# Inverse spectral transform, attention with normalization, and feed-forward on selected rows

A Trainium2 kernel in raw Bass, and a series of changes to it. Each change is traced through the code, then its result is given.

The kernel runs three stages, each with one instruction stream per engine, and orders the engines by explicit semaphores. Stage 1 scales spectral coefficients on the vector engine, multiplies them on the tensor engine into eight PSUM banks, and the scalar engine copies the results out and stores them to `spec`. Stage 2 pipelines 64 blocks through numbered slots: an inverse DFT, attention and normalization, while GPSIMD packs the rows that pass a mask into `recs` by indirect DMA and keeps their count. Stage 3 takes 1024 records a step, up to 16 steps, through a six-layer network in five PSUM banks, where scalar and vector engines form high and low parts of each activation of the first five layers. It then rounds `ps_y`, builds a one-hot update in `oc`, and GPSIMD scatters `oc` to the output rows listed in `dest`.

## The inputs

The reference program's inputs, by name, type and shape:

~~~text
x: float32 [64, 256, 257, 2]
L0_tok_sqrt_eig: float32 [1, 256, 257]
L0_tok_pct: float32 [257, 256, 256]
L0_attn_K: float32 [512, 512]
L0_attn_temperature: float32 [1]
L0_attn_bias: float32 [1]
L0_ffn_W: float32 [7, 160, 160]
L0_ffn_b: float32 [7, 160]
~~~

## The kernel

This version passes the check below. Parts that the changes do not touch are left out, as marked.

~~~python
from contextlib import ExitStack
import numpy as np
import concourse.bass as bass
from concourse import mybir
F32 = mybir.dt.float32
F32R = mybir.dt.float32r
U32 = mybir.dt.uint32
ACT = mybir.ActivationFunctionType
ALU = mybir.AluOpType
AX_X = mybir.AxisListType.X
P = 128
NB, NLAT, MMAX, NLON = 64, 256, 257, 512
TILES = NLAT // P
CH = NLON // P
EPS = 1e-5
GM = 8
GROUPS = (MMAX - 1) // GM
RING1 = 4
ROW = 40
OUT_LO, OUT_W = 128, 32
FAR = 1048576.0
HALF = NLON // 2
MID = 5
WCOLS = 3 * P + 224
TJ = 8
MAGIC = 12582912.0
def wait(eng, sem, value):
    if isinstance(value, int) and value <= 0:
        return
    eng.wait_ge(sem, value)
def stage1_spectrum(nc, ctx0, xs_in, pct_in, se_in, spec, recs):
    with ExitStack() as ctx:
        def sb(name, shape, dt=F32):
            return ctx.enter_context(nc.sbuf_tensor(name, shape, dt))
        def sem(name):
            return ctx.enter_context(nc.semaphore(name))
# ... lines 37 to 40 left out
        stage = sb("stage", [P, 2, GM, NLAT])
        rec0 = sb("rec0", [P, 32, ROW])
        bank = [ctx.enter_context(nc.psum_tensor(f"s1b{i}", [P, 2, NLAT], F32)) for i in range(8)]
        se_loaded = sem("se_loaded")
# ... lines 45 to 52 left out
        @block.sync
        def _(sp):
            def load(g, b):
                sp.dma_start(xg[:, b], xs_in[:, bass.ds(g * GM * 2, GM * 2), :]).then_inc(loaded[b], 16)
                sp.dma_start(pg[:, b], pct_in[:, bass.ds(g * GM * 2, GM * 2), :]).then_inc(loaded[b], 16)
            sp.dma_start(se[:, :], se_in).then_inc(se_loaded, 16)
            for b in range(RING1):
                load(b, b)
            with nc.sync.Fori(RING1, GROUPS - RING1 + 1, RING1) as g0:
                for b in range(RING1):
                    sp.wait_ge(summed, g0 + (b - RING1 + 1))
                    load(g0 + b, b)
            sp.wait_ge(summed, GROUPS - RING1 + 1)
            sp.dma_start(xg[:, 0, 0:2], xs_in[:, GROUPS * GM * 2:, :]).then_inc(loaded[0], 16)
            sp.dma_start(pg[:, 0, 0:2], pct_in[:, GROUPS * GM * 2:, :]).then_inc(loaded[0], 16)
        @block.vector
        def _(dve):
            def scale(g, b):
                wait(dve, summed, g - 1)
                nc.vector.tensor_tensor(
                    cg[:, b % 2], xg[:, b], se_view(g), ALU.mult).then_inc(scaled, 1)
            def se_view(g):
                v = se[:, bass.ds(g * GM * 2, GM * 2)]
                return v.unsqueeze(2).to_broadcast([P, GM * 2, P])
            nc.vector.memset(rec0[:, :, 1:ROW], 0.0).then_inc(rec_filled, 1)
            nc.vector.memset(rec0[:, :, 0:1], FAR).then_inc(rec_filled, 1)
            dve.wait_ge(se_loaded, 16)
            for b in range(RING1):
                dve.wait_ge(loaded[b], 32)
                scale(b, b)
            with nc.vector.Fori(RING1, GROUPS - RING1 + 1, RING1) as g0:
                for b in range(RING1):
                    dve.wait_ge(loaded[b], g0 * (32 // RING1) + 32)
                    scale(g0 + b, b)
            dve.wait_ge(loaded[0], 32 * (GROUPS // RING1 + 1))
            dve.wait_ge(summed, GROUPS - 1)
            nc.vector.tensor_tensor(
                cg[:, 0, 0:2], xg[:, 0, 0:2],
                se[:, GROUPS * GM * 2:].unsqueeze(2).to_broadcast([P, 2, P]), ALU.mult).then_inc(scaled, 1)
        @block.tensor
        def _(pe):
            def multiply(g, b):
                pe.wait_ge(scaled, g + 1)
                wait(pe, copied, (g - 1) * 4)
                for m in range(GM):
                    for h in range(2):
                        last = nc.tensor.matmul(bank[(b % 2) * 4 + m // 2][:, m % 2, :],
                                                cg[:, b % 2, m * 2 + h, :], pg[:, b, m * 2 + h, :],
                                                start=(h == 0), stop=(h == 1))
                last.then_inc(summed, 1)
            for b in range(RING1):
                multiply(b, b)
            with nc.tensor.Fori(RING1, GROUPS - RING1 + 1, RING1) as g0:
                for b in range(RING1):
                    multiply(g0 + b, b)
            pe.wait_ge(scaled, GROUPS + 1)
            pe.wait_ge(copied, (GROUPS - 1) * 4)
            for h in range(2):
                last = nc.tensor.matmul(bank[0][:, 0, :], cg[:, 0, h, :], pg[:, 0, h, :],
                                        start=(h == 0), stop=(h == 1))
            last.then_inc(summed, 1)
        @block.scalar
        def _(act):
            def copy_out(g, b):
                act.wait_ge(summed, g + 1)
                if isinstance(g, int):
                    wait(act, stored[b % 2], 32 * (g // 2))
                else:
                    act.wait_ge(stored[b % 2], g * 16 - 16 * (b % 2))
                for j in range(4):
                    nc.scalar.copy(stage[:, b % 2, 2 * j:2 * j + 2, :],
                                   bank[(b % 2) * 4 + j][:, :, :]).then_inc(copied, 1)
                act.wait_ge(copied, g * 4 + 4)
                for c in range(2):
                    act.dma_start(spec[:, bass.ds(g * GM + c * NLAT, GM), :],
                                  stage[c * NB:(c + 1) * NB, b % 2]).then_inc(stored[b % 2], 16)
            for b in range(RING1):
                copy_out(b, b)
            with nc.scalar.Fori(RING1, GROUPS - RING1 + 1, RING1) as g0:
                for b in range(RING1):
                    copy_out(g0 + b, b)
            act.wait_ge(summed, GROUPS + 1)
            act.wait_ge(stored[0], 32 * (GROUPS // 2))
            nc.scalar.copy(stage[:, 0, 0, :], bank[0][:, 0, :]).then_inc(copied, 1)
            act.wait_ge(copied, GROUPS * 4 + 1)
            act.dma_start(spec[:, NLAT, :], stage[0:NB, 0, 0, :]).then_inc(stored[0], 16)
            act.wait_ge(stored[0], 32 * (GROUPS // 2) + 16)
            act.wait_ge(stored[1], 32 * (GROUPS // 2))
        @block.gpsimd
        def _(pool):
            pool.wait_ge(rec_filled, 2)
            view = recs.rearrange("(p q r) w -> p q r w", p=P, r=32)
            for q in range(4):
                pool.dma_start(view[:, q], rec0[:, :, :]).then_inc(rec_stored, 16)
            pool.wait_ge(rec_stored, 64)
def stage2_blocks(nc, ctx0, K_in, temp_in, bias_in, dft_in, band_in, weight16_in, row_in, tri_in, ident_in,
                  spec, recs, out, count_i):
    with ExitStack() as ctx:
        def sb(name, shape, dt=F32):
            return ctx.enter_context(nc.sbuf_tensor(name, shape, dt))
        def sem(name):
            return ctx.enter_context(nc.semaphore(name))
# ... lines 155 to 185 left out
        v4 = sb("v4", [P, 2, TILES * 4])
        rec = sb("rec", [P, 4, TILES, ROW])
        bn1 = sb("bn1", [P, TILES, 6])
        bn2 = sb("bn2", [P, TILES, 6])
# ... lines 190 to 208 left out
        ps_dft = [ctx.enter_context(nc.psum_tensor(f"ps_dft{i}", [P, NLON], F32)) for i in range(2)]
        ps_kx = [ctx.enter_context(nc.psum_tensor(f"ps_kx{i}", [P, NLON], F32)) for i in range(2)]
        ps_av = [ctx.enter_context(nc.psum_tensor(f"ps_av{i}", [P, NLON], F32)) for i in range(2)]
        ps_l = ctx.enter_context(nc.psum_tensor("ps_l", [P, TILES, NLAT], F32))
        ps_pT = ctx.enter_context(nc.psum_tensor("ps_pT", [P, TILES, NLAT], F32))
# ... lines 214 to 249 left out
        dve_wb = sem("dve_wb")
        dve_v4 = sem("dve_v4")
        pool_l = sem("pool_l")
        pool_nmx = sem("pool_nmx")
        pool_ve = sem("pool_ve")
        pool_rstd1 = sem("pool_rstd1")
        pool_rstd2 = sem("pool_rstd2")
        pool_sc2 = sem("pool_sc2")
        pool_above = sem("pool_above")
        pool_mask = sem("pool_mask")
        pool_idx = sem("pool_idx")
        pool_rec = sem("pool_rec")
        rec_sent = [sem(f"rec_sent{i}") for i in range(4)]
        cnt_stored = sem("cnt_stored")
        block = ctx.enter_context(nc.Block())
        CONSTS = 11
        FIRST, LAST = -2, NB + 2
        LOOP = (3, NB - 5)
        def settled(eng):
            eng.nop(nofuse=True)
        def slots(eng, slot):
            for i in range(FIRST, LOOP[0]):
                slot(i, i % 4, lambda n: 0 <= n < NB)
            with eng.Fori(LOOP[0], LOOP[1] - 3, 4) as i0:
                for u in range(4):
                    slot(i0 + u, (LOOP[0] + u) % 4, lambda n: True)
            for i in range(LOOP[1], LAST + 1):
                slot(i, i % 4, lambda n: 0 <= n < NB)
        @block.sync
        def _(sp):
            for dst, src in ((dft[:, :, :], dft_in), (Kf[:, :, :], K_in), (band[:, :, :], band_in),
                             (w16[:, :], weight16_in), (tri[:, :], tri_in), (ident[:, :], ident_in),
                             (temp[:, :], temp_in.to_broadcast([P, 1])), (bias[:, :], bias_in.to_broadcast([P, 1])),
                             (rows[:, :], row_in)):
                sp.dma_start(dst, src).then_inc(const_loaded, 16)
            def load(n, k):
                sp.dma_start(xt[:, k].rearrange("p (h q) w -> p h (q w)", h=2),
                             spec[n].rearrange("(h p q) w -> p h (q w)", h=2, q=2)).then_inc(x_loaded[k], 16)
            for n in range(4):
                load(n, n)
            def slot(i, k, has):
                if has(i + 6):
                    sp.wait_ge(pe_dft, (i + 2) * 2 + 2)
                    load(i + 6, (k + 2) % 4)
                if has(i - 2):
                    sp.wait_ge(act_out, (i - 2) * 2 + 2)
                    sp.dma_start(out[i - 2].rearrange("(t p) w -> p t w", p=P),
                                 o[:, k % 2]).then_inc(out_stored[k % 2], 16)
            for i in range(FIRST, LOOP[0]):
                slot(i, i % 4, lambda n: 0 <= n < NB)
            with nc.sync.Fori(LOOP[0], LOOP[1] - 7, 4) as i0:
                for u in range(4):
                    slot(i0 + u, (LOOP[0] + u) % 4, lambda n: True)
            for i in range(LOOP[1] - 4, LAST + 1):
                slot(i, i % 4, lambda n: 0 <= n < NB)
            sp.wait_ge(out_stored[0], 16 * NB // 2)
            sp.wait_ge(out_stored[1], 16 * NB // 2)
        @block.tensor
        def _(pe):
            def product3(out_ap, pairs):
                n = len(pairs)
                for j, (whi, wlo, mhi, mlo) in enumerate(pairs):
                    nc.tensor.matmul(out_ap, whi, mhi, start=(j == 0), stop=False)
                    nc.tensor.matmul(out_ap, whi, mlo, start=False, stop=False)
                    last = nc.tensor.matmul(out_ap, wlo, mhi, start=False, stop=(j == n - 1))
                return last
            def keys(i, k):
                pe.wait_ge(dve_xTlo, i * 2 + 2)
                pe.wait_ge(act_xThi, i * 2 + 2)
                for b in range(2):
                    for e in (2 * b, 2 * b + 1):
                        last = product3(ps_kx[b][:, (e % 2) * NLAT:(e % 2 + 1) * NLAT],
                                        [(Khi[:, d, e * P:(e + 1) * P], Klo[:, d, e * P:(e + 1) * P],
                                          xThi[:, k % 2, d, :], xTlo[:, k % 2, d, :]) for d in range(CH)])
                    last.then_inc(pe_key, 1)
            def probs_T(n):
                pe.wait_ge(act_exp, n * 2 + 2)
                wait(pe, dve_pTlo, n)
                for t in range(TILES):
                    for s in range(TILES):
                        last = nc.tensor.transpose(ps_pT[:, s, t * P:(t + 1) * P],
                                                   pr[:, t, s * P:(s + 1) * P], ident[:, :])
                last.then_inc(pe_pT, 1)
            def inverse_dft(n, k):
                pe.wait_ge(x_loaded[k], n * 4 + (16 - 4 * k))
                for t in range(TILES):
                    wait(pe, dve_h, (n - 1) * 4 + 2 * t + 2)
                    for q in range(2):
                        for c in range(2):
                            last = nc.tensor.matmul(ps_dft[t][:, q * HALF:(q + 1) * HALF],
                                                    xt[:, k, c * 2 + q, t * P:(t + 1) * P],
                                                    dft[:, c * 2 + q, :], start=(c == 0), stop=(c == 1))
                    last.then_inc(pe_dft, 1)
            def attend(n, k):
                pe.wait_ge(act_pThi, n + 1)
                pe.wait_ge(dve_pTlo, n + 1)
                pe.wait_ge(act_xnhi, n + 1)
                pe.wait_ge(dve_xnlo, n + 1)
                for t in range(TILES):
                    wait(pe, dve_h2, (n - 1) * 2 + t + 1)
                    product3(ps_av[t][:, :],
                             [(pThi[:, s, t * P:(t + 1) * P], pTlo[:, s, t * P:(t + 1) * P],
                               xnhi[:, k, s, :], xnlo[:, k, s, :]) for s in range(TILES)]).then_inc(pe_av, 1)
            def rank(n, k):
                pe.wait_ge(pool_mask, n * 4 + 4)
                pe.wait_ge(act_tanh, n + 2 if not isinstance(n, int) else min(n + 2, NB))
                nc.tensor.matmul(ps_l[:, 0, 0:3], tri[:, :], mask3[:, k % 2, :], start=True, stop=False)
                nc.tensor.matmul(ps_l[:, 0, 0:3], ones[:, :], acc3[:, k % 2, :],
                                 start=False, stop=True).then_inc(pe_rank, 1)
            def x_T(n, k):
                pe.wait_ge(dve_xn, n * 2 + 2)
                wait(pe, dve_keylo, n * 2)
                wait(pe, act_keyhi, n * 2)
                for t in range(TILES):
                    for d in range(CH):
                        last = nc.tensor.transpose(ps_kx[t][:, d * P:(d + 1) * P],
                                                   xn[:, k % 2, t, d * P:(d + 1) * P], ident[:, :])
                    last.then_inc(pe_xT, 1)
            def logits(i, k):
                pe.wait_ge(dve_keylo, i * 2 + 2)
                pe.wait_ge(act_keyhi, i * 2 + 2)
                wait(pe, act_tanh, i)
                wait(pe, act_pos, i - 1)
                for t in range(TILES):
                    last = product3(ps_l[:, t, :],
                                    [(keyhi[:, e, t * P:(t + 1) * P], keylo[:, e, t * P:(t + 1) * P],
                                      xThi[:, k % 2, e, :], xTlo[:, k % 2, e, :]) for e in range(CH)])
                last.then_inc(pe_logit, 1)
# ... lines 378 to 461 left out
        def _(dve):
            def slot(i, k, has):
# ... lines 464 to 512 left out
                if has(i - 2):
# ... lines 514 to 521 left out
                    dve.wait_ge(dve_x2, n * 2 + 2)
                    wait(dve, dve_v4, n)
                    for t in range(TILES):
                        last = nc.vector.scalar_tensor_tensor(out=wb[:, t, :], in0=x2[:, r2, t, 64:128], scalar=0.5,
# ... lines 526 to 528 left out
                    nc.vector.tensor_reduce(v4[:, r2, :], wb[:, :, :].rearrange("p t (g w) -> p (t g) w", w=16),
                                            AX_X, ALU.max).then_inc(dve_v4, 1)
                if has(i + 2):
                    n, r4 = i + 2, (k + 2) % 4
# ... lines 533 to 568 left out
            slots(nc.vector, slot)
        @block.gpsimd
        def _(pool):
            def slot(i, k, has):
                if has(i - 1):
                    pool.wait_ge(act_tanh, i)
                    wait(pool, act_exp, (i - 1) * 2)
                    nc.gpsimd.tensor_tensor(lg[:, :, :], th[:, :, :], band[:, :, :], ALU.add).then_inc(pool_l, 1)
                    pool.wait_ge(dve_max, i * 2)
                    settled(pool)
                    nc.gpsimd.tensor_scalar(nmx[:, :], mx[:, :], -1.0, None, ALU.mult).then_inc(pool_nmx, 1)
                if has(i - 2):
                    n, r2 = i - 2, k % 2
                    pool.wait_ge(dve_mv2, n * 2 + 2)
                    settled(pool)
                    nc.gpsimd.tensor_scalar(ve[:, 1, :], mv2[:, r2, :, 1], EPS, None, ALU.add).then_inc(pool_ve, 1)
                    pool.wait_ge(pool_ve, n + 1 + (min(n + 4, NB) if isinstance(n, int) else n + 4))
                    nc.gpsimd.tensor_tensor(rstd2[:, r2, :], ve[:, 1, :], mhalf[:, :], ALU.pow).then_inc(pool_rstd2, 1)
                    pool.wait_ge(pool_rstd2, n + 1)
                    wait(pool, act_out, (n - 1) * 2)
                    settled(pool)
                    nc.gpsimd.tensor_scalar(sc2[:, r2, :], rstd2[:, r2, :], 1.0, None, ALU.add).then_inc(pool_sc2, 1)
                    for t in range(TILES):
                        nc.gpsimd.tensor_scalar(sh2[:, r2, t:t + 1], mv2[:, r2, t, 0:1], rstd2[:, r2, t:t + 1], -1.0,
                                                ALU.mult, ALU.mult).then_inc(pool_sc2, 1)
                if has(i - 3):
                    n, r4, r2 = i - 3, (k + 1) % 4, (k + 1) % 2
                    if isinstance(n, int):
                        wait(pool, rec_sent[r4], 32 * (n // 4))
                    else:
                        pool.wait_ge(rec_sent[r4], n * 8 - 8 * r4)
                    pool.wait_ge(dve_v4, n + 1)
                    pool.wait_ge(act_pos, n + 1)
                    settled(pool)
                    nc.gpsimd.tensor_scalar(nom[:, :], mask3[:, r2, 0:2], -FAR, FAR, ALU.mult,
                                            ALU.add).then_inc(pool_idx, 1)
                    pool.wait_ge(pool_idx, n * 3 + 1)
                    nc.gpsimd.tensor_tensor(fidx[:, :], pos[:, r2, 0:2], nom[:, :], ALU.add).then_inc(pool_idx, 1)
                    pool.wait_ge(pool_idx, n * 3 + 2)
                    settled(pool)
                    nc.gpsimd.tensor_copy(idx[:, r4, :], fidx[:, :]).then_inc(pool_idx, 1)
                    nc.gpsimd.tensor_copy(rec[:, r4, :, 0], rows[:, :]).then_inc(pool_rec, 1)
                    nc.gpsimd.tensor_copy(rec[:, r4, :, 1:5],
                                          v4[:, r2, :].rearrange("p (t g) -> p t g", t=TILES)).then_inc(pool_rec, 1)
                    nc.gpsimd.tensor_copy(rec[:, r4, :, 5], x2[:, r2, :, 29]).then_inc(pool_rec, 1)
                    pool.wait_ge(act_out, n * 2 + 2)
                    settled(pool)
                    nc.gpsimd.tensor_copy(rec[:, r4, :, 8:ROW],
                                          o[:, r2, :, OUT_LO:OUT_LO + OUT_W]).then_inc(pool_rec, 1)
                    pool.wait_ge(pool_rec, n * 4 + 4)
                    pool.wait_ge(pool_idx, n * 3 + 3)
                    settled(pool)
                    nc.gpsimd.tensor_scalar(rows[:, :], rows[:, :], float(NLAT * 16), None, ALU.add)
                    for t in range(TILES):
                        nc.gpsimd.indirect_dma_start(
                            out=recs[:, :], out_offset=bass.IndirectOffsetOnAxis(ap=idx[:, r4, t:t + 1], axis=0),
                            in_=rec[:, r4, t, :], in_offset=None, bounds_check=NB * NLAT - 1,
                            oob_is_err=False).then_inc(rec_sent[r4], 16)
                if has(i - 2):
                    n, r2 = i - 2, k % 2
                    pool.wait_ge(dve_x2, n * 2 + 2)
                    settled(pool)
                    nc.gpsimd.tensor_scalar(above[:, :, :], x2[:, r2, :, 0:2], 0.5, None, ALU.is_ge).then_inc(pool_above, 1)
                    pool.wait_ge(pool_above, n + 1)
                    nc.gpsimd.tensor_tensor(mask3[:, r2, 0:2], above[:, :, 0], above[:, :, 1], ALU.mult).then_inc(pool_mask, 1)
                    nc.gpsimd.tensor_copy(acc3[:, r2, 0:1], acc3[:, 1 - r2, 2:3]).then_inc(pool_mask, 1)
                    pool.wait_ge(pool_mask, n * 4 + 2)
                    nc.gpsimd.tensor_tensor(acc3[:, r2, 1:2], acc3[:, r2, 0:1], mask3[:, r2, 0:1],
                                            ALU.add).then_inc(pool_mask, 1)
                    pool.wait_ge(pool_mask, n * 4 + 3)
                    nc.gpsimd.tensor_tensor(acc3[:, r2, 2:3], acc3[:, r2, 1:2], mask3[:, r2, 1:2],
                                            ALU.add).then_inc(pool_mask, 1)
                    if not isinstance(n, int) or n + 1 < NB:
                        pool.wait_ge(pool_mask, n * 4 + 4)
                if has(i + 2):
                    n, r4 = i + 2, (k + 2) % 4
                    pool.wait_ge(dve_mv1, n * 2 + 2)
                    settled(pool)
                    nc.gpsimd.tensor_scalar(ve[:, 0, :], mv1[:, r4, :, 1], EPS, None, ALU.add).then_inc(pool_ve, 1)
                    pool.wait_ge(pool_ve, (max(n - 3, 0) if isinstance(n, int) else n - 3) + n + 1)
                    wait(pool, dve_xn, (n - 3) * 2)
                    nc.gpsimd.tensor_tensor(rstd1[:, r4, :], ve[:, 0, :], mhalf[:, :], ALU.pow).then_inc(pool_rstd1, 1)
            pool.wait_ge(const_loaded, 16 * 9)
            pool.wait_ge(consts_set, 5)
            slots(nc.gpsimd, slot)
            for r in range(4):
                pool.wait_ge(rec_sent[r], 32 * (NB // 4))
            nc.gpsimd.tensor_copy(count_i[:, :], pos[:, (NB - 1) % 2, 2:3])
def stage3_ffn(nc, W1_in, Wm_in, W7_in, bias_in, sel_in, iota_in, ident_in, recs, out, count_i):
    with ExitStack() as ctx:
        def sb(name, shape, dt=F32):
            return ctx.enter_context(nc.sbuf_tensor(name, shape, dt))
        def sem(name):
            return ctx.enter_context(nc.semaphore(name))
        W1f = sb("W1f", [64, 6, P])
        W1h = sb("W1h", [64, 6, P], F32R)
        W1l = sb("W1l", [64, 6, P])
        W1 = sb("W1", [64, 6, P], F32R)
        Wf = sb("Wf", [P, MID, WCOLS])
        Whi = sb("Whi", [P, MID, WCOLS], F32R)
        Wlo = sb("Wlo", [P, MID, WCOLS], F32R)
        W7 = sb("W7", [P, 5])
        fb = sb("fb", [P, 13])
        sel = sb("sel", [64, 2])
        iota = sb("iota", [P, 16])
        ident = sb("ident3", [P, P])
        rt = sb("rt", [P, 2, TJ, ROW])
        n16 = sb("n16", [P, TJ, 4])
        oph = sb("oph", [P, TJ], F32R)
        feat = sb("feat", [P, TJ, 64])
        xin = sb("xin", [64, TJ * P], F32R)
        act_f = sb("act_f", [P, 2, 5, 512])
        act_hi = sb("act_hi", [P, 2, 5, 512], F32R)
        act_lo = sb("act_lo", [P, 2, 5, 512], F32R)
        res = sb("res", [P, 4, 2 * TJ])
        hot = sb("hot", [P, 2 * TJ, 16])
        oc = sb("oc", [P, TJ, OUT_W])
        dest = sb("dest", [P, TJ], U32)
        ps_main = [ctx.enter_context(nc.psum_tensor(f"ps_main{i}", [P, 512], F32)) for i in range(5)]
        ps_x = [ctx.enter_context(nc.psum_tensor(f"ps_x{i}", [P, 512], F32)) for i in range(2)]
        ps_y = ctx.enter_context(nc.psum_tensor("ps_y", [P, 2 * TJ], F32))
        w_loaded = sem("w_loaded")
        w_hi = sem("w_hi")
        w_lo = sem("w_lo")
        w1_lo = sem("w1_lo")
        feat_zero = sem("feat_zero")
        rec_loaded = [sem(f"rec_loaded{i}") for i in range(2)]
        rec_used = sem("rec_used")
        feat_part = sem("feat_part")
        feat_made = sem("feat_made")
        feat_T = sem("feat_T")
        xin_made = sem("xin_made")
        pe_layer = sem("pe_layer")
        act_relu = sem("act_relu")
        dve_relu = sem("dve_relu")
        dve_relo = sem("dve_relo")
        pe_y = sem("pe_y")
        dve_res = sem("dve_res")
        dve_hot = sem("dve_hot")
        scattered = sem("scattered")
        block = ctx.enter_context(nc.Block())
        LAYERS = MID + 1
        order = (0, 1, 2, 3, 4)
        def steps(eng, body):
            count = eng.value_load(count_i[0:1, 0:1], min_val=0, max_val=NB * NLAT)
            with eng.Fori(0, NB * NLAT // (TJ * P)) as s:
                with eng.If(count > s * (TJ * P)):
                    body(s)
        @block.sync
        def _(sp):
            for dst, src in ((W1f[:, :, :], W1_in), (Wf[:, :, :], Wm_in), (W7[:, :], W7_in), (fb[:, :], bias_in),
                             (sel[:, :], sel_in), (iota[:, :], iota_in), (ident[:, :], ident_in)):
                sp.dma_start(dst, src).then_inc(w_loaded, 16)
            def body(s):
                if True:
                    sp.wait_ge(rec_used, s)
                sp.dma_start(rt[:, 0], recs[bass.ds(s * (TJ * P), TJ * P), :]
                             .rearrange("(p j) w -> p j w", p=P)).then_inc(rec_loaded[0], 16)
            steps(nc.sync, body)
        @block.vector
        def _(dve):
            nc.vector.memset(feat[:, :, :], 0.0).then_inc(feat_zero, 1)
            dve.wait_ge(w_loaded, 16 * 7)
            dve.wait_ge(w_hi, 2)
            nc.vector.tensor_tensor(Wlo[:, :, :], Wf[:, :, :], Whi[:, :, :].bitcast(F32), ALU.subtract).then_inc(w_lo, 1)
            nc.vector.tensor_tensor(W1l[:, :, :], W1f[:, :, :], W1h[:, :, :].bitcast(F32), ALU.subtract).then_inc(w1_lo, 1)
            dve.wait_ge(w1_lo, 1)
            nc.vector.tensor_scalar(W1l[:, :, :], W1l[:, :, :], sel[:, 1:2], None, ALU.mult).then_inc(w1_lo, 1)
            dve.wait_ge(w1_lo, 2)
            nc.vector.scalar_tensor_tensor(
                out=W1[:, :, :].rearrange("p a b -> p (a b)"), in0=W1h[:, :, :].bitcast(F32).rearrange("p a b -> p (a b)"),
                scalar=sel[:, 0:1], in1=W1l[:, :, :].rearrange("p a b -> p (a b)"), op0=ALU.mult, op1=ALU.add).then_inc(w_lo, 1)
            dve.wait_ge(feat_zero, 1)
            def body(s):
                r = rt[:, 0]
                v = r[:, :, 1:5]
                dve.wait_ge(rec_loaded[0], s * 16 + 16)
                dve.wait_ge(feat_T, s)
                nc.vector.tensor_scalar(n16[:, :, :], v, 0.0, 16.0, ALU.is_gt, ALU.mult).then_inc(feat_part, 1)
                nc.vector.tensor_copy(oph[:, :], r[:, :, 5]).then_inc(feat_part, 1)
                dve.wait_ge(feat_part, s * 2 + 2)
                f4 = feat[:, :, :].rearrange("p j (q w) -> p j q w", q=2)
                for at in (0, 4):
                    nc.vector.tensor_tensor(f4[:, :, :, at:at + 2], n16[:, :, :].rearrange("p j (b q) -> p j q b", q=2),
                                            v.rearrange("p j (b q) -> p j q b", q=2), ALU.subtract).then_inc(feat_made, 1)
                high = oph[:, :].bitcast(F32).unsqueeze(2).to_broadcast([P, TJ, 2])
                for at in (2, 6):
                    nc.vector.tensor_copy(f4[:, :, :, at], high).then_inc(feat_made, 1)
                nc.vector.tensor_tensor(f4[:, :, :, 3], r[:, :, 5].unsqueeze(2).to_broadcast([P, TJ, 2]), high,
                                        ALU.subtract).then_inc(feat_made, 1)
                for L in range(LAYERS):
                    for i, g in enumerate(order):
                        done = s * (5 * LAYERS) + (5 * L + i + 1)
                        dve.wait_ge(pe_layer, done)
                        if L < LAYERS - 1:
                            dve.wait_ge(act_relu, s * (5 * MID) + (5 * L + i + 1))
                        col = (L if g < 4 else 6 + L)
                        nc.vector.tensor_scalar(act_f[:, L % 2, g], ps_main[g][:, :], fb[:, col:col + 1], 0.0,
                                                ALU.add, ALU.max).then_inc(dve_relu, 1)
                        if L < LAYERS - 1:
                            dve.wait_ge(dve_relu, done)
                            nc.vector.tensor_tensor(act_lo[:, L % 2, g], act_f[:, L % 2, g],
                                                    act_hi[:, L % 2, g].bitcast(F32), ALU.subtract).then_inc(dve_relo, 1)
                dve.wait_ge(pe_y, s + 1)
                nc.vector.tensor_scalar(res[:, 0], ps_y[:, :], fb[:, 12:13], -1.0, ALU.add, ALU.max).then_inc(dve_res, 1)
                dve.wait_ge(dve_res, s * 4 + 1)
                nc.vector.tensor_scalar(res[:, 1], res[:, 0], 16.0, MAGIC, ALU.min, ALU.add).then_inc(dve_res, 1)
                dve.wait_ge(dve_res, s * 4 + 2)
                nc.vector.tensor_scalar(res[:, 2], res[:, 1], -MAGIC, 0.0, ALU.add, ALU.max).then_inc(dve_res, 1)
                dve.wait_ge(dve_res, s * 4 + 3)
                nc.vector.tensor_scalar(res[:, 3], res[:, 2], 15.0, None, ALU.min).then_inc(dve_res, 1)
                dve.wait_ge(dve_res, s * 4 + 4)
                nc.vector.tensor_tensor(hot[:, :, :], iota[:, :].unsqueeze(1).to_broadcast([P, 2 * TJ, 16]),
                                        res[:, 3].unsqueeze(2).to_broadcast([P, 2 * TJ, 16]), ALU.is_equal).then_inc(dve_hot, 1)
                dve.wait_ge(dve_hot, s + 1)
                dve.wait_ge(scattered, s * (16 * TJ))
                for q in range(2):
                    nc.vector.scalar_tensor_tensor(out=oc[:, :, q * 16:(q + 1) * 16], in0=hot[:, q * TJ:(q + 1) * TJ],
                                                   scalar=2.0, in1=r[:, :, 8 + q * 16:24 + q * 16],
                                                   op0=ALU.mult, op1=ALU.add)
                nc.vector.tensor_copy(dest[:, :], r[:, :, 0]).then_inc(rec_used, 1)
            steps(nc.vector, body)
        @block.scalar
        def _(act):
            act.wait_ge(w_loaded, 16 * 7)
            nc.scalar.copy(Whi[:, :, :], Wf[:, :, :]).then_inc(w_hi, 1)
            nc.scalar.copy(W1h[:, :, :], W1f[:, :, :]).then_inc(w_hi, 1)
            def body(s):
                act.wait_ge(feat_T, s + 1)
                for a in range(2):
                    nc.scalar.copy(xin[:, a * 512:(a + 1) * 512], ps_x[a][0:64, :]).then_inc(xin_made, 1)
                for L in range(LAYERS - 1):
                    for i, g in enumerate(order):
                        act.wait_ge(pe_layer, s * (5 * LAYERS) + (5 * L + i + 1))
                        col = (L if g < 4 else 6 + L)
                        nc.scalar.activation(act_hi[:, L % 2, g], ps_main[g][:, :], ACT.Relu,
                                             bias=fb[:, col:col + 1]).then_inc(act_relu, 1)
            steps(nc.scalar, body)
        @block.tensor
        def _(pe):
            pe.wait_ge(w_loaded, 16 * 7)
            pe.wait_ge(w_lo, 2)
            def body(s):
                pe.wait_ge(feat_made, s * 5 + 5)
                pe.nop(nofuse=True)
                for j in range(TJ):
                    last = nc.tensor.transpose(ps_x[j // 4][0:64, (j % 4) * P:(j % 4 + 1) * P], feat[:, j, :], ident[:, :])
                last.then_inc(feat_T, 1)
                pe.wait_ge(xin_made, s * 2 + 2)
                pe.wait_ge(dve_relu, s * (5 * LAYERS))
                for g in range(4):
                    nc.tensor.matmul(ps_main[g][:, :], W1[:, g // 2, :], xin[:, (g % 2) * 512:(g % 2 + 1) * 512],
                                     start=True, stop=True).then_inc(pe_layer, 1)
                for g in range(4):
                    last = nc.tensor.matmul(ps_main[4][:, :], W1[:, 2 + g, :], xin[:, (g % 2) * 512:(g % 2 + 1) * 512],
                                            start=(g == 0), stop=(g == 3))
                last.then_inc(pe_layer, 1)
                for L in range(1, LAYERS):
                    src = (L - 1) % 2
                    def ready(i):
                        pe.wait_ge(dve_relo, s * (5 * MID) + (5 * (L - 1) + i + 1))
                    def product(out_ap, lo, hi, cols, g, start, stop):
                        w = L - 1
                        nc.tensor.matmul(out_ap, Whi[lo:hi, w, cols], act_hi[lo:hi, src, g], start=start, stop=False)
                        nc.tensor.matmul(out_ap, Whi[lo:hi, w, cols], act_lo[lo:hi, src, g], start=False, stop=False)
                        return nc.tensor.matmul(out_ap, Wlo[lo:hi, w, cols], act_hi[lo:hi, src, g], start=False, stop=stop)
                    def main(g):
                        ready(g)
                        product(ps_main[g][:, :], 0, P, slice(0, P), g, True, False)
                    def rest(g):
                        product(ps_main[g][:, :], 32 * g, 32 * g + 32, slice(P, 2 * P), 4, False, True).then_inc(pe_layer, 1)
                    main(0)
                    main(1)
                    main(2)
                    ready(4)
                    rest(0)
                    rest(1)
                    rest(2)
                    main(3)
                    rest(3)
                    for g in range(4):
                        at = 2 * P + 96 - 32 * g
                        product(ps_main[4][:, :], 0, P, slice(at, at + P), g, g == 0, False)
                    product(ps_main[4][:, :], 0, P, slice(2 * P + 224, 3 * P + 224), 4, False, True).then_inc(pe_layer, 1)
                pe.wait_ge(dve_relu, s * (5 * LAYERS) + 5 * LAYERS)
                pe.wait_ge(dve_res, s * 4)
                for q in range(2):
                    for j in range(TJ):
                        g = q * 2 + j // 4
                        c = slice((j % 4) * P, (j % 4 + 1) * P)
                        a = (LAYERS - 1) % 2
                        nc.tensor.matmul(ps_y[:, q * TJ + j:q * TJ + j + 1], act_f[:, a, g, c], W7[:, 0:1],
                                         start=True, stop=False)
                        last = nc.tensor.matmul(ps_y[:, q * TJ + j:q * TJ + j + 1], act_f[:, a, 4, c], W7[:, 1 + g:2 + g],
                                                start=False, stop=True)
                last.then_inc(pe_y, 1)
            steps(nc.tensor, body)
        @block.gpsimd
        def _(pool):
            out_rows = out.rearrange("n k (g w) -> (n k g) w", w=OUT_W)
            def body(s):
                pool.wait_ge(rec_used, s + 1)
                pool.nop(nofuse=True)
                for j in range(TJ):
                    nc.gpsimd.indirect_dma_start(
                        out=out_rows, out_offset=bass.IndirectOffsetOnAxis(ap=dest[:, j:j + 1], axis=0),
                        in_=oc[:, j, :], in_offset=None, bounds_check=NB * NLAT * (NLON // OUT_W) - 1,
                        oob_is_err=False).then_inc(scattered, 16)
                pool.wait_ge(scattered, s * (16 * TJ) + 16 * TJ)
                pool.nop(nofuse=True)
            steps(nc.gpsimd, body)
def build(nc, xs, pct, se, K, temp, bias, W1, Wm, W7, fb, dft, band, w16, row, tri, ident, sel, iota, out):
    ctx = ExitStack()
    with ctx:
        spec = nc.dram_tensor("spec", (NB, 2 * NLAT, NLAT), F32, kind="Internal").ap()
        recs = nc.dram_tensor("recs", (NB * NLAT, ROW), F32, kind="Internal").ap()
        count_i = ctx.enter_context(nc.sbuf_tensor("count_i", [P, 1], U32))
        stage1_spectrum(nc, ctx, xs, pct, se, spec, recs)
        stage2_blocks(nc, ctx, K, temp, bias, dft, band, w16, row, tri, ident, spec, recs, out, count_i)
        stage3_ffn(nc, W1, Wm, W7, fb, sel, iota, ident, recs, out, count_i)
def constants():
    p = np.arange(P)[:, None].astype(np.float64)
    j = np.arange(HALF)[None, :].astype(np.float64)
    dft = np.zeros((P, 4, HALF))
# ... lines 893 to 902 left out
    w16 = np.tile(16.0 - np.arange(16), 4)[None, :].repeat(P, 0)
# ... lines 904 to 913 left out
def ffn_layout(W, b):
    T = W.transpose(0, 2, 1)
    W1 = np.zeros((64, 6, P), W.dtype)
    for q in range(2):
        for r, d in enumerate((0, 1, 30, 30, 0, 1, 30)):
            W1[32 * q + r, q] = T[0, d, 0:P]
            for g in (2 * q, 2 * q + 1):
                W1[32 * q + r, 2 + g, 32 * g:32 * g + 32] = T[0, d, P:]
    Wm = np.zeros((P, MID, WCOLS), W.dtype)
    for w in range(MID):
        t = T[1 + w]
        Wm[:, w, 0:P] = t[0:P, 0:P]
# ... lines 926 to 938 left out
def kernel(**inputs):
# ... lines 940 to 942 left out
    x = np.asarray(inputs["x"])
    xs = x.reshape(NB, 2, P, MMAX, 2).transpose(2, 3, 1, 4, 0).reshape(P, MMAX * 2, P)
    pct = np.asarray(inputs["L0_tok_pct"]).reshape(MMAX, 2, P, NLAT).transpose(2, 0, 1, 3).reshape(P, MMAX * 2, NLAT)
    se = np.asarray(inputs["L0_tok_sqrt_eig"])[0].reshape(2, P, MMAX).transpose(1, 2, 0).reshape(P, MMAX * 2)
    K = np.asarray(inputs["L0_attn_K"]).reshape(CH, P, NLON).transpose(1, 0, 2)
# ... lines 948 to 952 left out
    for name, a in arrays.items():
        a = np.ascontiguousarray(a)
        sent[f"in_{name}_dram"] = a
        args.append(nc.dram_tensor(f"in_{name}_dram", a.shape, mybir.dt.from_np(a.dtype), kind="ExternalInput").ap())
    args.append(nc.dram_tensor("out_0_dram", (NB, NLAT, NLON), F32, kind="ExternalOutput").ap())
# ... lines 958 to 961 left out
~~~

## The check

Each version is built for the chip and then run in the instruction-level simulator with its race detector on. The run must end, and the outputs must be finite and agree with the reference within bounds. A version can fail by a data race (a PSUM bank conflict among them), a semaphore race, a deadlock, NaN or inf, wrong values, a read of memory that it has not written, or a refusal by the build. The simulator fills memory that was never written with NaN and refuses most reads of bytes that still belong to an earlier tile.

## Change 1, to the kernel above

~~~diff
--- before.py
+++ after.py
@@ -264,7 +264,7 @@
         block = ctx.enter_context(nc.Block())
         CONSTS = 11
         FIRST, LAST = -2, NB + 2
-        LOOP = (3, NB - 5)
+        LOOP = (7, NB - 5)
         def settled(eng):
             eng.nop(nofuse=True)
         def slots(eng, slot):
@@ -672,7 +672,7 @@
         sel = sb("sel", [64, 2])
         iota = sb("iota", [P, 16])
         ident = sb("ident3", [P, P])
-        rt = sb("rt", [P, 2, TJ, ROW])
+        rt = sb("rt", [P, 1, TJ, ROW])
         n16 = sb("n16", [P, TJ, 4])
         oph = sb("oph", [P, TJ], F32R)
         feat = sb("feat", [P, TJ, 64])
@@ -692,8 +692,9 @@
         w_lo = sem("w_lo")
         w1_lo = sem("w1_lo")
         feat_zero = sem("feat_zero")
-        rec_loaded = [sem(f"rec_loaded{i}") for i in range(2)]
+        rec_loaded = sem("rec_loaded")
         rec_used = sem("rec_used")
+        oc_free = sem("oc_free")
         feat_part = sem("feat_part")
         feat_made = sem("feat_made")
         feat_T = sem("feat_T")
@@ -720,14 +721,14 @@
                              (sel[:, :], sel_in), (iota[:, :], iota_in), (ident[:, :], ident_in)):
                 sp.dma_start(dst, src).then_inc(w_loaded, 16)
             def body(s):
-                if True:
-                    sp.wait_ge(rec_used, s)
+                sp.wait_ge(rec_used, s + 1)
                 sp.dma_start(rt[:, 0], recs[bass.ds(s * (TJ * P), TJ * P), :]
-                             .rearrange("(p j) w -> p j w", p=P)).then_inc(rec_loaded[0], 16)
+                             .rearrange("(p j) w -> p j w", p=P)).then_inc(rec_loaded, 16)
             steps(nc.sync, body)
         @block.vector
         def _(dve):
             nc.vector.memset(feat[:, :, :], 0.0).then_inc(feat_zero, 1)
+            nc.vector.memset(rt[:, 0], 0.0).then_inc(rec_used, 1)
             dve.wait_ge(w_loaded, 16 * 7)
             dve.wait_ge(w_hi, 2)
             nc.vector.tensor_tensor(Wlo[:, :, :], Wf[:, :, :], Whi[:, :, :].bitcast(F32), ALU.subtract).then_inc(w_lo, 1)
@@ -742,8 +743,7 @@
             def body(s):
                 r = rt[:, 0]
                 v = r[:, :, 1:5]
-                dve.wait_ge(rec_loaded[0], s * 16 + 16)
-                dve.wait_ge(feat_T, s)
+                dve.wait_ge(rec_loaded, s * 16 + 16)
                 nc.vector.tensor_scalar(n16[:, :, :], v, 0.0, 16.0, ALU.is_gt, ALU.mult).then_inc(feat_part, 1)
                 nc.vector.tensor_copy(oph[:, :], r[:, :, 5]).then_inc(feat_part, 1)
                 dve.wait_ge(feat_part, s * 2 + 2)
@@ -781,7 +781,7 @@
                 nc.vector.tensor_tensor(hot[:, :, :], iota[:, :].unsqueeze(1).to_broadcast([P, 2 * TJ, 16]),
                                         res[:, 3].unsqueeze(2).to_broadcast([P, 2 * TJ, 16]), ALU.is_equal).then_inc(dve_hot, 1)
                 dve.wait_ge(dve_hot, s + 1)
-                dve.wait_ge(scattered, s * (16 * TJ))
+                dve.wait_ge(oc_free, s + 1)
                 for q in range(2):
                     nc.vector.scalar_tensor_tensor(out=oc[:, :, q * 16:(q + 1) * 16], in0=hot[:, q * TJ:(q + 1) * TJ],
                                                    scalar=2.0, in1=r[:, :, 8 + q * 16:24 + q * 16],
@@ -815,7 +815,6 @@
                     last = nc.tensor.transpose(ps_x[j // 4][0:64, (j % 4) * P:(j % 4 + 1) * P], feat[:, j, :], ident[:, :])
                 last.then_inc(feat_T, 1)
                 pe.wait_ge(xin_made, s * 2 + 2)
-                pe.wait_ge(dve_relu, s * (5 * LAYERS))
                 for g in range(4):
                     nc.tensor.matmul(ps_main[g][:, :], W1[:, g // 2, :], xin[:, (g % 2) * 512:(g % 2 + 1) * 512],
                                      start=True, stop=True).then_inc(pe_layer, 1)
@@ -865,9 +864,10 @@
             steps(nc.tensor, body)
         @block.gpsimd
         def _(pool):
+            nc.gpsimd.memset(oc[:, :, :], 0.0).then_inc(oc_free, 1)
             out_rows = out.rearrange("n k (g w) -> (n k g) w", w=OUT_W)
             def body(s):
-                pool.wait_ge(rec_used, s + 1)
+                pool.wait_ge(rec_used, s + 2)
                 pool.nop(nofuse=True)
                 for j in range(TJ):
                     nc.gpsimd.indirect_dma_start(
@@ -875,7 +875,7 @@
                         in_=oc[:, j, :], in_offset=None, bounds_check=NB * NLAT * (NLON // OUT_W) - 1,
                         oob_is_err=False).then_inc(scattered, 16)
                 pool.wait_ge(scattered, s * (16 * TJ) + 16 * TJ)
-                pool.nop(nofuse=True)
+                pool.sem_inc(oc_free, 1)
             steps(nc.gpsimd, body)
 def build(nc, xs, pct, se, K, temp, bias, W1, Wm, W7, fb, dft, band, w16, row, tri, ident, sel, iota, out):
     ctx = ExitStack()
~~~

The change starts `LOOP` at 7, gives `rt` one slot preset by a memset, guards `oc` with `oc_free`, and drops the `feat_T` and first-layer `dve_relu` waits. Two things are to be checked: whether `feat` and `ps_main` are rewritten only after their last readers finish, and whether the shifted counts of `rec_used` and `oc_free` order every reuse of `rt` and `oc`.

The last readers of `feat` in a step are the eight transposes, counted by `feat_T`. The scalar engine waits for `feat_T` at s + 1 before its `xin` copies, the tensor engine waits for `xin_made` at 2s + 2 before any layer, and the vector engine waits for `pe_layer`. It leaves step s with the transposes finished. `ps_main` is last read by layer 5's `tensor_scalar` instructions, which bring `dve_relu` to 30s + 30. The tensor engine waits for that number ahead of the `ps_y` matmuls, before step s + 1 begins. Both rewrites are ordered.

`rec_used` is 1 after the memset of `rt[:, 0]` and s + 2 after step s's `dest` copy, that step's last vector instruction. The load asks for s + 1: the memset and s finished steps. GPSIMD asks for s + 2: this step's `oc` and `dest`.

`oc_free` is 1 after the `oc` memset, and `pool.sem_inc(oc_free, 1)` follows the wait for `scattered` at 128s + 128. A count of s + 1 means the memset and all scatters of s steps, so each reuse is ordered. Starting `LOOP` at 7 instead of 3 moves slots 3 to 6 from the loop to the unrolled range; 7 and 3 leave the same remainder by 4, so in the printed lines each slot keeps its buffer numbers and its counts.

Verdict: it passes the check.

Result: the version passed the check.

## Change 2, to the kernel above

~~~diff
--- before.py
+++ after.py
@@ -760,12 +760,11 @@
                     for i, g in enumerate(order):
                         done = s * (5 * LAYERS) + (5 * L + i + 1)
                         dve.wait_ge(pe_layer, done)
-                        if L < LAYERS - 1:
-                            dve.wait_ge(act_relu, s * (5 * MID) + (5 * L + i + 1))
                         col = (L if g < 4 else 6 + L)
                         nc.vector.tensor_scalar(act_f[:, L % 2, g], ps_main[g][:, :], fb[:, col:col + 1], 0.0,
                                                 ALU.add, ALU.max).then_inc(dve_relu, 1)
                         if L < LAYERS - 1:
+                            dve.wait_ge(act_relu, s * (5 * MID) + (5 * L + i + 1))
                             dve.wait_ge(dve_relu, done)
                             nc.vector.tensor_tensor(act_lo[:, L % 2, g], act_f[:, L % 2, g],
                                                     act_hi[:, L % 2, g].bitcast(F32), ALU.subtract).then_inc(dve_relo, 1)
@@ -810,7 +809,6 @@
             pe.wait_ge(w_lo, 2)
             def body(s):
                 pe.wait_ge(feat_made, s * 5 + 5)
-                pe.nop(nofuse=True)
                 for j in range(TJ):
                     last = nc.tensor.transpose(ps_x[j // 4][0:64, (j % 4) * P:(j % 4 + 1) * P], feat[:, j, :], ident[:, :])
                 last.then_inc(feat_T, 1)
@@ -868,14 +866,12 @@
             out_rows = out.rearrange("n k (g w) -> (n k g) w", w=OUT_W)
             def body(s):
                 pool.wait_ge(rec_used, s + 1)
-                pool.nop(nofuse=True)
                 for j in range(TJ):
                     nc.gpsimd.indirect_dma_start(
                         out=out_rows, out_offset=bass.IndirectOffsetOnAxis(ap=dest[:, j:j + 1], axis=0),
                         in_=oc[:, j, :], in_offset=None, bounds_check=NB * NLAT * (NLON // OUT_W) - 1,
                         oob_is_err=False).then_inc(scattered, 16)
                 pool.wait_ge(scattered, s * (16 * TJ) + 16 * TJ)
-                pool.nop(nofuse=True)
             steps(nc.gpsimd, body)
 def build(nc, xs, pct, se, K, temp, bias, W1, Wm, W7, fb, dft, band, w16, row, tri, ident, sel, iota, out):
     ctx = ExitStack()
~~~

The change moves the vector engine's `act_relu` wait from before the `act_f` write to after it, and removes three `nop` instructions in the last stage. Two things are to be checked: whether the scalar and vector reads of one `ps_main[g]` bank are kept apart in time, and whether the `rec_used` wait alone holds the indirect DMAs until `oc` and `dest` are written.

For layer L below 5 and group i, the vector engine waits for `pe_layer` at 30s + 5L + i + 1, and the scalar engine waits for the same number before its `nc.scalar.activation` into `act_hi`. Both then read `ps_main[g]`, 128 partitions of 512 float32, or 2048 bytes each: one whole PSUM bank in all four quadrants. The moved `act_relu` wait stands behind the `tensor_scalar` that reads the bank, so it orders the subtraction's read of `act_hi` but not that read of the bank.

In step 0, layer 0, group 0, `pe_layer` at 1 releases both engines onto `ps_main[0]`, with no wait between the two reads. The Trainium skill's page "PSUM — Partial Sum Buffer" states that a ScalarE read and a VectorE read of one bank and quadrant collide.

The `dest` copy that raises `rec_used` follows both `oc` writes on the vector engine's strict FIFO queue. The skill's page "DMA: Bandwidth & Descriptors" puts semaphore waits on the issuing sequencer, before dispatch, so that place holds. The two reads of `ps_main[0]` stay unordered and can return corrupted data.

Verdict: it fails with a data race.

Result: the version failed with a data race.

~~~text
PsumBankConflict: PSUM bank conflict (core 0): Activation READ(ps_main0) and the earlier DVE READ(ps_main0) both use PSUM bank 0, partitions 0-31, and nothing orders them: the earlier instruction is DVE instruction #1974 and engine Activation is only synchronized with DVE instructions through #1973. Two engines may not access one 2048-byte PSUM bank within the same 32-partition quadrant at the same time, reads included and whether or not their bytes overlap (here partitions 0-127 on DVE and 0-127 on Activation): the bank is one single-ported RAM per partition and the hardware does not arbitrate. On trn2 the NEFF runs to completion and NRT reports TRAINIUM_NC_ERROR_TYPE_PSUM_COLLISION (NRT_EXEC_COMPLETED_WITH_ERR, code 1004), a colliding read can return corrupted data and a colliding Activation or DVE write is mostly dropped; measured for every pairing of a PE write, an Activation read or write and a DVE read or write in one block, clean across quadrants and across banks. Order the two with a semaphore wait, or put them on different banks. (neuron-cc's scheduler fences such pairs, in a pass concourse does not run; Tile serializes the accesses to each PSUM bank.)
[cut]
~~~

## Change 3, on top of change 1

~~~diff
--- before.py
+++ after.py
@@ -781,7 +781,7 @@
                 nc.vector.tensor_tensor(hot[:, :, :], iota[:, :].unsqueeze(1).to_broadcast([P, 2 * TJ, 16]),
                                         res[:, 3].unsqueeze(2).to_broadcast([P, 2 * TJ, 16]), ALU.is_equal).then_inc(dve_hot, 1)
                 dve.wait_ge(dve_hot, s + 1)
-                dve.wait_ge(oc_free, s + 1)
+                dve.wait_ge(scattered, s * (16 * TJ))
                 for q in range(2):
                     nc.vector.scalar_tensor_tensor(out=oc[:, :, q * 16:(q + 1) * 16], in0=hot[:, q * TJ:(q + 1) * TJ],
                                                    scalar=2.0, in1=r[:, :, 8 + q * 16:24 + q * 16],
@@ -815,6 +815,7 @@
                     last = nc.tensor.transpose(ps_x[j // 4][0:64, (j % 4) * P:(j % 4 + 1) * P], feat[:, j, :], ident[:, :])
                 last.then_inc(feat_T, 1)
                 pe.wait_ge(xin_made, s * 2 + 2)
+                pe.wait_ge(dve_relu, s * (5 * LAYERS))
                 for g in range(4):
                     nc.tensor.matmul(ps_main[g][:, :], W1[:, g // 2, :], xin[:, (g % 2) * 512:(g % 2 + 1) * 512],
                                      start=True, stop=True).then_inc(pe_layer, 1)
@@ -850,7 +851,6 @@
                         product(ps_main[4][:, :], 0, P, slice(at, at + P), g, g == 0, False)
                     product(ps_main[4][:, :], 0, P, slice(2 * P + 224, 3 * P + 224), 4, False, True).then_inc(pe_layer, 1)
                 pe.wait_ge(dve_relu, s * (5 * LAYERS) + 5 * LAYERS)
-                pe.wait_ge(dve_res, s * 4)
                 for q in range(2):
                     for j in range(TJ):
                         g = q * 2 + j // 4
~~~

The change makes the vector engine wait on `scattered` instead of `oc_free` before writing `oc`, restores the tensor engine's first-layer `dve_relu` wait, and removes its `dve_res` wait. Two things are to be checked: whether every earlier access to `oc`, in each step, is ordered before the vector engine's write, and whether `ps_y` has been read before the next step's matmuls overwrite it.

`oc` is accessed by `nc.gpsimd.memset(oc[:, :, :], 0.0)` once, by two `scalar_tensor_tensor` writes in each step, and by eight indirect DMAs that read it. Each DMA adds 16 to `scattered`, 128 a step, so `dve.wait_ge(scattered, s * (16 * TJ))` covers the DMAs of all s earlier steps. In step 0 it asks for 0 and is met at once.

The memset raises only `oc_free`, on which no engine waits any more. The other semaphores on which the vector engine waits in step 0, such as `rec_loaded`, `pe_layer`, `act_relu` and `pe_y`, are raised by sync, tensor, scalar or vector instructions, and none of those waits on GPSIMD. The memset and the first vector write of `oc` touch the same bytes with no order between them. Six layers in between are time, not a wait.

`ps_y` is safe. The vector engine waits for `dve_res` at 4s ahead of step s - 1's `hot`, and step s's 30 `dve_relu` increments, awaited as 30s + 30, come later. The two writes of `oc` race in step 0.

Verdict: it fails with a data race.

Result: the version failed with a data race.

~~~text
RaceCondition: Single-core race (core 0)
WRITE(oc) without proper synchronization with prior op WRITE(oc) which is Pool instruction #1547, but this WRITE is only synchronized with Pool instructions through #1546.
Prior Instruction I-7008 :  PL Memset out=[dt.float32@oc_set:[[256, 128], [1, 256]]] mode=Const constant=0  update:S[oc_free]++1
Current Instruction I-6502 : DVE TensorScalarPtr wait:S[scattered]>=R[DVE_tmp_6499] out=[dt.float32@oc_set:[[256, 128], [32, 8], [1, 16]]] in=[dt.float32@hot_set:[[256, 128], [1, 128]], 2, dt.float32@rt_set+8:[[320, 128], [40, 8], [1, 16]]] op0=AluOpType.mult reverse0=False op1=AluOpType.add reverse1=False apply_transpose=False is_tensor_scalar_addr=False is_scalar_tensor_tensor=True is_tensor_tensor_scan=False negate_second_output=False 
~~~

## Change 4, on top of change 1

~~~diff
--- before.py
+++ after.py
@@ -766,6 +766,7 @@
                         nc.vector.tensor_scalar(act_f[:, L % 2, g], ps_main[g][:, :], fb[:, col:col + 1], 0.0,
                                                 ALU.add, ALU.max).then_inc(dve_relu, 1)
                         if L < LAYERS - 1:
+                            dve.wait_ge(act_relu, s * (5 * MID) + (5 * L + i + 1))
                             dve.wait_ge(dve_relu, done)
                             nc.vector.tensor_tensor(act_lo[:, L % 2, g], act_f[:, L % 2, g],
                                                     act_hi[:, L % 2, g].bitcast(F32), ALU.subtract).then_inc(dve_relo, 1)
@@ -850,7 +851,6 @@
                         product(ps_main[4][:, :], 0, P, slice(at, at + P), g, g == 0, False)
                     product(ps_main[4][:, :], 0, P, slice(2 * P + 224, 3 * P + 224), 4, False, True).then_inc(pe_layer, 1)
                 pe.wait_ge(dve_relu, s * (5 * LAYERS) + 5 * LAYERS)
-                pe.wait_ge(dve_res, s * 4)
                 for q in range(2):
                     for j in range(TJ):
                         g = q * 2 + j // 4
~~~

The change adds an `act_relu` wait before the `act_lo` subtraction and removes the tensor engine's `dve_res` wait before the `ps_y` matmuls. Two things are to be checked: whether the count awaited on `act_relu` is always reached without the scalar engine depending on that subtraction, and whether the previous step's read of `ps_y` is ordered before the new matmuls by the waits that remain.

`act_relu` rises 25 times a step, once per activation of layers 0 to 4. The version it starts from already holds `dve.wait_ge(act_relu, s * (5 * MID) + (5 * L + i + 1))` ahead of the `act_f` write, and the added line asks for the same number. The scalar engine's activation waits for `pe_layer` at 30s + 5L + i + 1. Behind that count, for L above 0, the matmuls wait through `ready` for `dve_relo` counts no higher than 25s + 5L. The subtraction at hand supplies 25s + 5L + i + 1. It is outside the chain, so the added wait closes no circle.

Step s - 1's read of `ps_y` into `res[:, 0]` raises `dve_res`, and the vector engine waits for 4s before that step's `hot`. Only afterwards does it issue step s's 30 `act_f` writes, which carry `dve_relu` from 30s to 30s + 30. The tensor engine still waits for 30s + 30 directly before the `ps_y` matmuls. That count cannot appear until the old `ps_y` has been read.

Verdict: it passes the check.

Result: the version passed the check.

## Change 5, on top of change 4

~~~diff
--- before.py
+++ after.py
@@ -766,7 +766,6 @@
                         nc.vector.tensor_scalar(act_f[:, L % 2, g], ps_main[g][:, :], fb[:, col:col + 1], 0.0,
                                                 ALU.add, ALU.max).then_inc(dve_relu, 1)
                         if L < LAYERS - 1:
-                            dve.wait_ge(act_relu, s * (5 * MID) + (5 * L + i + 1))
                             dve.wait_ge(dve_relu, done)
                             nc.vector.tensor_tensor(act_lo[:, L % 2, g], act_f[:, L % 2, g],
                                                     act_hi[:, L % 2, g].bitcast(F32), ALU.subtract).then_inc(dve_relo, 1)
@@ -816,6 +815,7 @@
                     last = nc.tensor.transpose(ps_x[j // 4][0:64, (j % 4) * P:(j % 4 + 1) * P], feat[:, j, :], ident[:, :])
                 last.then_inc(feat_T, 1)
                 pe.wait_ge(xin_made, s * 2 + 2)
+                pe.wait_ge(dve_relu, s * (5 * LAYERS))
                 for g in range(4):
                     nc.tensor.matmul(ps_main[g][:, :], W1[:, g // 2, :], xin[:, (g % 2) * 512:(g % 2 + 1) * 512],
                                      start=True, stop=True).then_inc(pe_layer, 1)
~~~

The change removes the `act_relu` wait that stands between the `act_f` write and the `act_lo` subtraction and adds a `dve_relu` wait before the tensor engine's first-layer matmuls. Two things are to be checked: whether `act_hi` is complete before the subtraction reads it by a wait that remains, and whether the count awaited on `dve_relu` is reached in every step without needing those matmuls.

For each layer below 5 the vector engine's lines run: the `pe_layer` wait, `dve.wait_ge(act_relu, s * (5 * MID) + (5 * L + i + 1))`, the `act_f` write, the `dve_relu` wait, the `act_lo` subtraction. The activation that writes `act_hi[:, L % 2, g]` carries `.then_inc(act_relu, 1)`, and as 25 run in a step, in the same order of layers and groups, its own increment is number 25s + 5L + i + 1. The Trainium skill's page "PSUM — Partial Sum Buffer" states that an increment attached to an engine instruction fires on completion. The wait ahead of `act_f` therefore already finds `act_hi` complete, and the subtraction comes later in the same stream.

The added wait asks for 30s, which is 0 in step 0. For later steps the tensor engine has already waited for (s - 1) * 30 + 30, the same number, ahead of step s - 1's `W7` matmuls. Those increments come from `act_f` writes that need `pe_layer` no higher than 30s, while the matmuls behind the new line begin at 30s + 1. The wait is met on arrival.

Verdict: it passes the check.

Result: the version passed the check.
